# A change to a kernel

A Trainium2 kernel in Tile for eight cores. Each change is traced through the code before it is run; then its result is given, and at the end why.

## The inputs

From the reference program:

~~~python
kernel_name = 'mk_seq_postln_d2_jaxref_r8_37ae21'
~~~

The reference program's inputs, by name, type and shape, before any split over the cores:

~~~text
L0_attn_x: bfloat16 [4, 1024, 128]
L0_attn_t: bfloat16 [512, 128]
L0_ffn_w_shared_in: bfloat16 [128, 256]
L0_ffn_w_shared_out: bfloat16 [128, 128]
L0_ffn_w1_shared: bfloat16 [128, 256]
L0_ffn_w2: bfloat16 [8, 128, 128]
L0_ffn_w_gate: bfloat16 [128, 8]
L0_ffn_gate_bias: bfloat16 [8]
L1_attn_phazor: bfloat16 [128, 2]
L1_attn_phazor_init: bfloat16 [128, 2]
L1_attn_last_conv_re: bfloat16 [128]
L1_attn_last_conv_im: bfloat16 [128]
L1_ffn_w_shared_in: bfloat16 [128, 256]
L1_ffn_w_shared_out: bfloat16 [128, 128]
L1_ffn_w1_shared: bfloat16 [128, 256]
L1_ffn_w2: bfloat16 [8, 128, 128]
L1_ffn_w_gate: bfloat16 [128, 8]
L1_ffn_gate_bias: bfloat16 [8]
~~~

## The kernel

This version passes the check below.

~~~python
import concourse.bass as bass
from concourse import mybir
from concourse.replica_groups import get_dma_mask_from_physical, logical_to_physical_core_id, PhysicalAddress
bf16 = mybir.dt.bfloat16
f16 = mybir.dt.float16
f32 = mybir.dt.float32
Alu = mybir.AluOpType
Act = mybir.ActivationFunctionType
X_AX = mybir.AxisListType.X
SH = ("core_a", "core_b", "hbm")
EPS = 1e-5
def input_shard_spec():
    return {"L0_attn_x": (None, None, SH), "L0_attn_t": (None, SH)}
def kernel(tc, ins, outs):
    from contextlib import ExitStack
    with ExitStack() as st:
        _body(tc, ins, outs, st)
def _body(tc, ins, outs, st):
    nc = tc.nc
    out = outs[0]
    V, A, Gp, PE = nc.vector, nc.scalar, nc.gpsimd, nc.tensor
    cst = st.enter_context(tc.sbuf_pool(name="cst", bufs=1))
    wk = st.enter_context(tc.sbuf_pool(name="wk", bufs=2))
    dr = st.enter_context(tc.tile_pool(name="dr", bufs=1, space=bass.MemoryType.DRAM))
    ps = st.enter_context(tc.psum_pool(name="ps", bufs=1))
    def bank(name, tag, bufs, dt=f32):
        return ps.tile([128, 512], dt, name=name, tag=tag, bufs=bufs)
    def big(name):
        return bank(name, "big", 3)
    def acc_bank(name):
        return bank(name, "acc", 4)
    def tr_bank(name, dt=f32):
        return bank(name, "tr", 1, dt)
    def warm(dst, n):
        for _ in range(n):
            PE.matmul(dst, ident[:], wsrc, start=True, stop=True)
    st.enter_context(
        tc.manual_schedule(
            engines={mybir.EngineType.PE, mybir.EngineType.Activation, mybir.EngineType.DVE, mybir.EngineType.Pool}
        )
    )
    x_in, t_in = ins["L0_attn_x"], ins["L0_attn_t"]
    X = cst.tile([128, 4, 8, 16], bf16, name="X")
    TT = cst.tile([128, 640, 16], bf16, name="TT")
    tpad = dr.tile([256, 16], bf16, name="tpad")
    zt = cst.tile([128, 16], bf16, name="zt")
    praw = cst.tile([128, 6], bf16, name="praw")
    V.memset(zt[:], 0.0)
    def skew_ap(base, row0, nrows):
        a = base[row0 : row0 + 1, :]
        return bass.AP(a.tensor, a.offset, [[16, 64], [1, nrows * 16]])
    def flat(t):
        return t.rearrange("p u c -> p (u c)")
    W = []
    for L in ("L0_ffn", "L1_ffn"):
        d = {}
        d["win"] = cst.tile([128, 256], bf16, name=L + "win")
        d["w1"] = cst.tile([128, 256], bf16, name=L + "w1")
        d["wout"] = cst.tile([128, 128], bf16, name=L + "wout")
        d["w2"] = cst.tile([128, 8, 128], bf16, name=L + "w2")
        d["wg"] = cst.tile([128, 8], bf16, name=L + "wg")
        d["gb"] = cst.tile([1, 8], bf16, name=L + "gb")
        W.append(d)
    def load_small(q, L, d):
        q.dma_start(out=d["wg"][:], in_=ins[L + "_w_gate"][:, :])
        q.dma_start(out=d["w1"][:], in_=ins[L + "_w1_shared"][:, :])
        q.dma_start(out=d["win"][:], in_=ins[L + "_w_shared_in"][:, :])
        q.dma_start(out=d["gb"][:], in_=ins[L + "_gate_bias"][:].unsqueeze(0))
        q.dma_start(out=d["wout"][:], in_=ins[L + "_w_shared_out"][:, :])
    def load_w2(q, L, d):
        q.dma_start(out=d["w2"][:], in_=ins[L + "_w2"][:, :, :].rearrange("e h c -> h e c"))
    nc.sync.dma_start(out=X[:].rearrange("p b i c -> p (b i) c"), in_=x_in[:, :, :].rearrange("b (i j) c -> j (b i) c", j=128))
    nc.scalar.dma_start(out=tpad[192:256, :], in_=t_in[0:64, :])
    nc.sync.dma_start(out=flat(TT[0:64, 128:320, :]), in_=skew_ap(t_in, 1, 192))
    nc.scalar.dma_start(out=tpad[64:192, :], in_=zt[:])
    nc.sync.dma_start(out=flat(TT[0:64, 320:448, :]), in_=skew_ap(t_in, 193, 128))
    nc.scalar.dma_start(out=praw[:, 0:2], in_=ins["L1_attn_phazor"][:, :])
    nc.sync.dma_start(out=flat(TT[0:64, 448:576, :]), in_=skew_ap(t_in, 321, 128))
    nc.scalar.dma_start(out=tpad[0:64, :], in_=t_in[448:512, :])
    nc.sync.dma_start(out=flat(TT[0:64, 64:128, :]), in_=skew_ap(tpad, 129, 64))
    nc.sync.dma_start(out=flat(TT[0:64, 576:640, :]), in_=skew_ap(tpad, 1, 64))
    load_w2(nc.sync, "L0_ffn", W[0])
    load_small(nc.sync, "L0_ffn", W[0])
    nc.sync.dma_start(out=praw[:, 2:4], in_=ins["L1_attn_phazor_init"][:, :])
    nc.sync.dma_start(out=praw[:, 4:5], in_=ins["L1_attn_last_conv_re"][:].unsqueeze(1))
    nc.sync.dma_start(out=praw[:, 5:6], in_=ins["L1_attn_last_conv_im"][:].unsqueeze(1))
    flip = cst.tile([128, 128], bf16, name="flip")
    identb = cst.tile([128, 128], bf16, name="identb")
    ident = cst.tile([128, 128], f16, name="ident")
    wsrc = X[:].rearrange("p b i c -> p (b i c)")[:, 0:224]
    eps = cst.tile([128, 1], f32, name="eps")
    nhalf = cst.tile([128, 2], f32, name="nhalf")
    half = cst.tile([128, 1], f32, name="half")
    ones = cst.tile([1, 128], bf16, name="ones")
    iota = cst.tile([128, 512], f32, name="iota")
    scr = cst.tile([128, 1], f32, name="scr")
    for t, base, step in ((flip, -127, 1), (identb, 0, -1)):
        Gp.memset(t[:], 0.0)
        Gp.affine_select(
            out=t[:], in_=t[:], compare_op=Alu.not_equal, fill=1.0, base=base, pattern=[[step, 128]], channel_multiplier=1
        )
    Gp.memset(nhalf[:], -0.5)
    Gp.memset(half[:], 0.5)
    Gp.memset(eps[:], EPS)
    Gp.memset(ones[:], 1.0)
    A.activation(out=scr[:], in_=zt[:, 0:1], func=Act.Exp)
    a2s = cst.tile([128, 8, 64], f16, name="a2s")
    a2d = cst.tile([128, 8, 4, 16], f16, name="a2d")
    Kall = cst.tile([128, 8, 2], f32, name="Kall")
    Ks = cst.tile([128, 2], f32, name="Ks")
    x4 = cst.tile([128, 4, 128], bf16, name="x4")
    fin = cst.tile([128, 8, 4, 128], bf16, name="fin")
    cc = st.enter_context(tc.collective(replica_groups=[list(range(8))], shared_outs=[a2d[:], Kall[:], fin[:]], sems=6))
    s_a2a, s_k, *s_f = cc.sems
    Gp.tensor_copy(ident[:], identb[:])
    Gp.iota(iota[:], pattern=[[1, 512]], base=0, channel_multiplier=0, allow_small_or_imprecise_dtypes=True)
    sel = cst.tile([128, 8, 9], f32, name="sel")
    Gp.memset(sel[:], 0.0)
    for q in range(8):
        c = q - 1 if q % 2 else 8
        Gp.memset(sel[:, q, c : c + 1], 1.0)
    pf = cst.tile([128, 6], f32, name="pf")
    sm = cst.tile([128, 48], f32, name="sm")
    UB = cst.tile([128, 3, 17], f32, name="UB")
    UA = cst.tile([128, 3, 33], f32, name="UA")
    rt = cst.tile([128, 512], f32, name="rt")
    tmp = cst.tile([128, 2, 16], f32, name="tmp")
    msel = cst.tile([128, 9], f32, name="msel")
    def col(i, n=1):
        return sm[:, i : i + n]
    def stt(o, a, s, b, op0=Alu.mult, op1=Alu.add):
        return V.scalar_tensor_tensor(out=o, in0=a, scalar=s, in1=b, op0=op0, op1=op1)
    def ts(o, a, s, op=Alu.mult):
        return V.tensor_scalar(out=o, in0=a, scalar1=s, scalar2=None, op0=op)
    def table_head():
        V.tensor_copy(pf[:, 0:2], praw[:, 0:2])
        V.memset(UB[:, 0:3, 0:1], 0.0)
        V.tensor_mul(col(8, 2), pf[:, 0:2], pf[:, 0:2])
        V.memset(UA[:, 0:3, 0:1], 0.0)
        V.tensor_add(col(0), col(8), col(9))
        V.memset(UB[:, 1, 0:1], 1.0)
        V.memset(UA[:, 1, 0:1], 1.0)
        Gp.tensor_tensor(out=col(1), in0=col(0), in1=half[:], op=Alu.pow)
    def table_base1():
        ts(col(3), col(1), -1.0)
        V.reciprocal(col(2), col(1))
        A.activation(out=col(6), in_=col(1), func=Act.Exp, scale=-1.0)
        A.activation(out=rt[:], in_=iota[:], func=Act.Exp, scale=col(3))
        A.activation(out=scr[:], in_=zt[:, 0:1], func=Act.Silu)
    def table_base2():
        ts(UB[:, 1:3, 1], pf[:, 0:2], col(2))
    def power_step(P, k):
        ts(tmp[:, :, 0:k], P[:, 1:3, 1 : k + 1], P[:, 1, k : k + 1])
        h = (k + 1) // 2
        ts(P[:, 0, k - h + 1 : k + 1], P[:, 2, k - h + 1 : k + 1], -1.0)
        stt(P[:, 1:3, k + 1 : 2 * k + 1], P[:, 0:2, 1 : k + 1], P[:, 2, k : k + 1], tmp[:, :, 0:k])
    XF = cst.tile([128, 4, 8, 16], bf16, name="XF")
    pxf = tr_bank("pxf")
    PE.matmul(pxf[:], flip[:], X[:].rearrange("p b i c -> p b (i c)"), start=True, stop=True)
    pc = acc_bank("pc")
    PE.matmul(
        pc[:].rearrange("p (c f) -> p f c", c=16),
        identb[:],
        X[:].rearrange("p b i c -> p (b i) c"),
        start=True,
        stop=False,
        skip_group_check=True,
    )
    def conv_copy(d):
        hi = 128 * d + 128 if d < 4 else 576
        V.tensor_copy(flat(TT[64:128, 128 * d : hi, :]), flat(TT[0:64, 128 * d + 64 : hi + 64, :]))
    def conv_mm(d, last=False):
        for c in range(16):
            PE.matmul(
                pc[:].rearrange("p (c b i) -> p c b i", c=16, b=4)[:, c, :, d:8],
                TT[:, 128 * d : 128 + 128 * d, c],
                XF[:, :, 0 : 8 - d, c],
                start=False,
                stop=(last and c == 15),
                skip_group_check=True,
            )
    V.memset(TT[0:64, 0:64, :], 0.0)
    V.memset(TT[64:128, 576:640, :], 0.0)
    pid = nc.vector.partition_id()
    V.tensor_copy(msel[:], sel[:, bass.ds(pid, 1), :].rearrange("p a b -> p (a b)"))
    xfv = XF[:].rearrange("p b i c -> p (b i c)")
    V.tensor_copy(xfv, pxf[:])
    conv_copy(1)
    conv_mm(1)
    conv_copy(2)
    conv_mm(2)
    table_head()
    conv_copy(3)
    conv_mm(3)
    table_base1()
    table_base2()
    conv_copy(0)
    conv_mm(0)
    power_step(UB, 1)
    conv_copy(4)
    conv_mm(4, True)
    power_step(UB, 2)
    power_step(UB, 4)
    power_step(UB, 8)
    V.tensor_copy(UA[:, 1:3, 1], UB[:, 1:3, 16])
    ts(UB[:, 0, 9:17], UB[:, 2, 9:17], -1.0)
    pcv = pc[:].rearrange("p (c f) -> p f c", c=16)
    a2v = a2s[:].rearrange("p h (i c) -> p (h i) c", c=16)
    A.copy(a2v, pcv)
    inc = cc.remote_dma_broadcast_einops(
        a2d[:].rearrange("p q i c -> p q (i c)"), a2s[:], remote_sem=s_a2a, rearrange="R p S f -> S p R f"
    )
    cc.wait_inc(s_a2a, inc, acquire=[a2d[:]])
    for nm in ("w2", "wg", "w1", "win", "gb", "wout"):
        t = W[1][nm]
        Gp.memset(t[:, 0, 0:1] if nm == "w2" else t[:, 0:1], 0.0)
    load_w2(nc.sync, "L1_ffn", W[1])
    load_small(nc.sync, "L1_ffn", W[1])
    for k in (1, 2, 4):
        power_step(UA, k)
    CS = cst.tile([128, 2, 512], f16, name="CS")
    PQ = cst.tile([128, 2, 512], f16, name="PQ")
    E = cst.tile([128, 2, 512], f16, name="E")
    M = cst.tile([128, 2, 2, 256], f32, name="M")
    def table_half(h):
        def v(t):
            return t.rearrange("p k (a b) -> p k a b", b=16)
        tk = slice(256 * h, 256 * h + 256)
        ar, ai = (UA[:, k, 16 * h : 16 * h + 16].unsqueeze(2).to_broadcast([128, 16, 16]) for k in (1, 2))
        for k in range(2):
            br, bi = (UB[:, k + q, 0:16].unsqueeze(1).to_broadcast([128, 16, 16]) for q in (1, 0))
            Gp.tensor_mul(v(M[:, 0])[:, k], ar, br)
            Gp.tensor_mul(v(M[:, 1])[:, k], ai, bi)
            Gp.tensor_add(CS[:, k, tk], M[:, 0, k, :], M[:, 1, k, :])
    def table_e(k):
        Gp.tensor_mul(E[:, k, :], CS[:, k, :], rt[:])
    phr, phim = pf[:, 2:3], pf[:, 3:4]
    Dg = cst.tile([128, 3, 128], f16, name="Dg")
    def table_k():
        Gp.tensor_copy(KM[:, 0, 0:2], Ak)
        Gp.tensor_scalar(out=KM[:, 1, 0:1], in0=Ak[:, 1:2], scalar1=-1.0, scalar2=None, op0=Alu.mult)
        Gp.tensor_copy(KM[:, 1, 1:2], Ak[:, 0:1])
        Gp.tensor_copy(KT[:, 0, 2:3], Bk[:, 0:1])
        Gp.tensor_scalar(out=KT[:, 1, 2:3], in0=Bk[:, 1:2], scalar1=-1.0, scalar2=None, op0=Alu.mult)
        Gp.tensor_scalar(out=ll[:, 1:2], in0=ll[:, 1:2], scalar1=-1.0, scalar2=None, op0=Alu.mult)
        Gp.tensor_tensor(out=KP[:, :, 8], in0=ll, in1=msel[:, 8:9].to_broadcast([128, 2]), op=Alu.mult)
    def table_pq():
        for k, (x, y) in enumerate(((0, 2), (1, 0))):
            q = big("pq")
            PE.matmul(q[:], Dg[:, 0, :], CS[:, k, :], start=True, stop=False)
            PE.matmul(q[:], Dg[:, 1 if k else 2, :], CS[:, 1 - k, :], start=False, stop=True)
            A.copy(PQ[:, k, :], q[:])
    lam, ll, l512, t512, Ak, Bk = col(12, 3), col(16, 2), col(20, 3), col(24, 3), col(28, 2), col(30, 2)
    KM = cst.tile([128, 2, 3], f32, name="KM")
    KT = cst.tile([128, 2, 3], f32, name="KT")
    KP = cst.tile([128, 2, 9], f32, name="KP")
    K = cst.tile([128, 2], f32, name="K")
    def cmul(o, p, wr, wi, t):
        return [lambda: ts(col(t, 2), p[:, 1:3], wr), lambda: stt(o, p[:, 0:2], wi, col(t, 2))]
    def ua_steps():
        q = []
        for k in (8, 16):
            a, b, c = (slice(1, k + 1), slice(k // 2 + 1, k + 1), slice(k + 1, 2 * k + 1))
            q += [
                lambda k=k, a=a: ts(tmp[:, :, 0:k], UA[:, 1:3, a], UA[:, 1, k : k + 1]),
                lambda b=b: ts(UA[:, 0, b], UA[:, 2, b], -1.0),
                lambda k=k, a=a, c=c: stt(UA[:, 1:3, c], UA[:, 0:2, a], UA[:, 2, k : k + 1], tmp[:, :, 0:k]),
            ]
        return q + [lambda: ts(UA[:, 0, 17:33], UA[:, 2, 17:33], -1.0)]
    fill = [
        *ua_steps()[0:3],
        lambda: V.tensor_copy(pf[:, 2:6], praw[:, 2:6]),
        lambda: ts(lam, UB[:, 0:3, 1], col(6)),
        *ua_steps()[3:],
        *cmul(ll, lam, pf[:, 4:5], pf[:, 5:6], 34),
        lambda: ts(t512, UA[:, 0:3, 32], col(6)),
        lambda: ts(l512, t512, rt[:, 511:512]),
        *cmul(Ak, t512, phr, phim, 36),
        *cmul(Bk, l512, ll[:, 0:1], ll[:, 1:2], 38),
    ]
    def gap(n=1):
        for _ in range(n):
            if fill:
                fill.pop(0)()
    class Stats:
        def __init__(self, views, sq=False):
            self.views, self.n, self.sq = views, len(views), sq
            self.mv = wk.tile([128, 2, 2], f32, name="mv", tag="mv", bufs=6)
            self.rs = wk.tile([128, 2], f32, name="rs", tag="rs", bufs=6)
            self.ve = wk.tile([128, 2], f32, name="ve", tag="ve", bufs=6)
            self.bs = []
        def bn(self):
            for v in self.views:
                bs = wk.tile([128, 6], f32, name="bs", tag="bs", bufs=8)
                V.bn_stats(out=bs[:], in_=v)
                self.bs.append(bs)
        def ag(self):
            for i, bs in enumerate(self.bs):
                V.bn_aggr(out=self.mv[:, i, :], in_=bs[:])
        def fin(self):
            n = self.n
            if self.sq:
                A.activation(out=self.ve[:, 0:n], in_=self.mv[:, 0:n, 1], func=Act.Sqrt, bias=eps[:])
                return
            ts(self.ve[:, 0:n], self.mv[:, 0:n, 1], EPS, Alu.add)
            Gp.tensor_tensor(out=self.rs[:, 0:n], in0=self.ve[:, 0:n], in1=nhalf[:, 0:n], op=Alu.pow)
        def rec(self):
            if self.sq:
                V.reciprocal(self.rs[:, 0 : self.n], self.ve[:, 0 : self.n])
        def __getitem__(self, i):
            if i >= self.n:
                raise IndexError
            return self.views[i], self.mv[:, i, 0:1], self.rs[:, i : i + 1]
    def ln_stats(views):
        a, b = Stats(views[0:2]), Stats(views[2:4])
        a.bn()
        gap()
        a.ag()
        gap()
        a.fin()
        b.bn()
        gap()
        b.ag()
        gap()
        b.fin()
        return a, b
    def ln_norm(s, o, on_act=False):
        v, m, r = s
        if on_act:
            nb = wk.tile([128, 1], f32, name="nb", tag="nb", bufs=5)
            stt(nb[:], m, -1.0, r, op1=Alu.mult)
            A.activation(out=o, in_=v, func=Act.Identity, scale=r, bias=nb[:])
        else:
            V.tensor_scalar(out=o, in0=v, scalar1=m, scalar2=r, op0=Alu.subtract, op1=Alu.mult)
    def tr_tile():
        b = tr_bank("tr")
        return b[:, 0:256].bitcast(f16), b[:, 288:512]
    def tr_half(xn, h, pt):
        for i in (2 * h, 2 * h + 1):
            PE.transpose(pt[:, 128 * i : 128 * i + 128], xn[:, i, :], ident[:])
    def transpose_half(xn, xT, h, pt):
        tk = slice(256 * h, 256 * h + 256)
        tr_half(xn, h, pt)
        A.copy(xT[:, tk], pt[:, tk])
    def tiles(t):
        return [t[:, i, :] for i in range(4)]
    class Ffn:
        def __init__(self, xn, xT, w):
            self.xn, self.xT, self.w = xn, xT, w
            self.hs, self.p, self.g = [], [], []
            self.acc, self.zs, self.zw = [None] * 4, [None] * 4, [None] * 4
        def up_mm(self, p, h, c):
            tk = slice(256 * h, 256 * h + 256)
            for k, nm in enumerate(("w1", "win")):
                PE.matmul(p[:, 256 * k : 256 * k + 256], self.w[nm][:, c : c + 128], self.xT[:, tk], start=True, stop=True)
        def bias(self):
            pl = acc_bank("pl")[:, 0:16].rearrange("p (i e) -> p i e", e=8)
            PE.matmul(
                pl, ones[:], self.w["gb"][:].unsqueeze(1).to_broadcast([1, 2, 8]), start=True, stop=False, skip_group_check=True
            )
            return pl
        def up_a(self, h, pl):
            pa = big("pa")
            self.up_mm(pa, h, 0)
            for i in range(2):
                PE.matmul(
                    pl[:, i, :],
                    self.xT[:, 256 * h + 128 * i : 256 * h + 128 * i + 128],
                    self.w["wg"][:],
                    start=False,
                    stop=True,
                    skip_group_check=True,
                )
            sg = wk.tile([128, 512], f16, name="sg", tag="sg")
            A.activation(out=sg[:], in_=pa[:], func=Act.Silu)
            self.p.append([sg, pl])
        def up_b(self, h):
            pb = acc_bank("pb")
            self.up_mm(pb, h, 128)
            self.p[h].append(pb)
        def gate(self, h):
            hd = wk.tile([128, 2, 256], f16, name="hd", tag="hd")
            sg, _, pb = self.p[h]
            V.tensor_tensor(out=hd[:].rearrange("p k t -> p (k t)"), in0=pb[:], in1=sg[:], op=Alu.mult)
            self.hs.append(hd)
        def route(self, h):
            def g(name, n=8, dt=f32):
                return wk.tile([128, 2, n], dt, name=name, tag=name, bufs=3)
            m8, D, Th, dn, Ex, Mk, Wm = (g(n) for n in ("m8", "D", "Th", "dn", "Ex", "Mk", "Wm"))
            sx, rx, wd = g("sx", 1), g("rx", 1), g("wd", 8, f16)
            self.g.append(wd)
            pl, b2 = self.p[h][1], [128, 2, 8]
            first = [
                lambda: V.max(out=m8[:, 0, :], in_=pl[:, 0, :]),
                lambda: V.max(out=m8[:, 1, :], in_=pl[:, 1, :]),
                lambda: V.tensor_tensor(out=D[:], in0=pl, in1=m8[:, :, 0:1].to_broadcast(b2), op=Alu.subtract),
                lambda: V.tensor_tensor(out=Mk[:], in0=pl, in1=m8[:, :, 1:2].to_broadcast(b2), op=Alu.is_ge),
            ]
            def tanh():
                A.activation(out=Th[:], in_=D[:], func=Act.Tanh, scale=0.5)
            second = [
                lambda: V.tensor_scalar(out=dn[:], in0=Th[:], scalar1=-1.0, scalar2=1.0, op0=Alu.mult, op1=Alu.add),
                lambda: V.reciprocal(dn[:], dn[:]),
                lambda: stt(Ex[:], Th[:], 1.0, dn[:], op0=Alu.add, op1=Alu.mult),
                lambda: V.tensor_reduce(out=sx[:, :, 0], in_=Ex[:], axis=X_AX, op=Alu.add),
                lambda: V.tensor_tensor(out=Wm[:], in0=Ex[:], in1=Mk[:], op=Alu.mult),
                lambda: V.reciprocal(rx[:], sx[:]),
                lambda: V.tensor_tensor(out=wd[:], in0=Wm[:], in1=rx[:].to_broadcast(b2), op=Alu.mult),
            ]
            return first, tanh, second
        def down(self, i, direct=()):
            h, j = divmod(i, 2)
            self.zs[i] = []
            for k in range(2):
                zs = wk.tile([128, 128, 4], bf16, name="zs", tag="zs", bufs=8)
                z = big("z")
                PE.matmul(
                    z[:], self.hs[h][:, 0, 128 * j : 128 * j + 128], self.w["w2"][:, 4 * k : 4 * k + 4, :], start=True, stop=True
                )
                zv = z[:].rearrange("p (e c) -> p e c", e=4)
                if k in direct:
                    self.zs[i].append(zv.rearrange("p e c -> p c e"))
                else:
                    A.copy(zs[:].rearrange("p c e -> p e c"), zv)
                    self.zs[i].append(zs[:])
            self.zw[i] = [None, None]
        def weigh(self, i, k, eng=V):
            zw = wk.tile([128, 128, 4], bf16, name="zw", tag="zw", bufs=8)
            wd = self.g[i // 2][:, i % 2, 4 * k : 4 * k + 4]
            eng.tensor_tensor(
                out=zw[:], in0=self.zs[i][k], in1=wd.unsqueeze(1).to_broadcast([128, 128, 4]), op=Alu.mult
            )
            self.zw[i][k] = zw
        def summ(self, i):
            h, j = divmod(i, 2)
            a = acc_bank("acc")[:, 0:128]
            PE.matmul(a, self.hs[h][:, 1, 128 * j : 128 * j + 128], self.w["wout"][:], start=True, stop=False)
            PE.matmul(a, ident[:], self.xn[:, i, :], start=False, stop=False)
            for e in range(8):
                PE.matmul(a, ident[:], self.zw[i][e // 4][:, :, e % 4], start=False, stop=(e == 7))
            self.acc[i] = a
    def zip_emit(a, b):
        a, b = list(a), list(b)
        while a or b:
            for q in (a, b):
                if q:
                    q.pop(0)()
                else:
                    gap()
    def ffn_mid(f, xn, xT, sA, sB, tr):
        pt, wr = tr
        pl = f.bias()
        for i in range(2):
            ln_norm(sA[i], xn[:, i, :])
        transpose_half(xn, xT, 0, pt)
        f.up_a(0, pl)
        for i in range(2):
            ln_norm(sB[i], xn[:, 2 + i, :])
        gap(4)
        tr_half(xn, 1, pt)
        f.up_b(0)
        ra, ta, sa = f.route(0)
        ra[0]()
        ra[1]()
        V.tensor_copy(xT[:, 256:512], pt[:, 256:512])
        ra[2]()
        ra[3]()
        ta()
        gap()
        f.gate(0)
        f.up_a(1, f.bias())
        f.up_b(1)
        f.down(0)
        rb, tb, sb = f.route(1)
        zip_emit(sa, rb)
        tb()
        f.gate(1)
        for i in range(1, 4):
            f.down(i)
        return sb
    def ffn_back(f, sb, xo, wr, sq=False, mid=lambda: None):
        st_ = [None] * 4
        def weigh(i, k):
            f.weigh(i, k)
        if sq:
            A.activation(out=scr[:], in_=eps[:], func=Act.Sqrt)
        def acc(i):
            f.summ(i)
            st_[i] = Stats([f.acc[i]], sq)
        weigh(0, 0)
        sb[0]()
        weigh(0, 1)
        acc(0)
        sb[1]()
        weigh(1, 0)
        sb[2]()
        weigh(1, 1)
        acc(1)
        for u in sb[3:]:
            u()
            gap()
        st_[0].bn()
        weigh(2, 0)
        st_[0].ag()
        gap()
        st_[0].fin()
        weigh(2, 1)
        acc(2)
        st_[1].bn()
        weigh(3, 0)
        st_[1].ag()
        gap()
        st_[1].fin()
        weigh(3, 1)
        acc(3)
        st_[0].rec()
        ln_norm(st_[0][0], xo[0], True)
        st_[2].bn()
        gap()
        st_[2].ag()
        st_[1].rec()
        ln_norm(st_[1][0], xo[1], True)
        mid()
        st_[2].fin()
        st_[3].bn()
        gap()
        st_[3].ag()
        gap()
        st_[3].fin()
        st_[2].rec()
        ln_norm(st_[2][0], xo[2], False)
        return st_[3]
    x1 = cst.tile([128, 4, 128], f16, name="x1")
    x1T = cst.tile([128, 512], f16, name="x1T")
    x2 = cst.tile([128, 4, 128], f16, name="x2")
    x2T = cst.tile([128, 512], f16, name="x2T")
    def q3(t):
        return t.rearrange("p (q c) -> p q c", c=16)
    a2v = [a2d[:, :, i, :] for i in range(4)]
    tr = tr_tile()
    warm(tr[1], 28)
    f = Ffn(x1, x1T, W[0])
    sA, sB = ln_stats(a2v)
    table_half(0)
    sb = ffn_mid(f, x1, x1T, sA, sB, tr)
    table_half(1)
    tr2 = []
    def mid():
        tr2.extend(tr_tile())
        transpose_half(x2, x2T, 0, tr2[0])
        warm(tr2[1], 2)
    s3 = ffn_back(f, sb, tiles(x2), tr[1], False, mid)
    pt, wr = tr2
    AA = cst.tile([128, 2, 512], f16, name="AA")
    G = cst.tile([128, 2, 512], f16, name="G")
    Y = cst.tile([128, 2, 512], f16, name="Y")
    def rotate(h):
        tk = slice(256 * h, 256 * h + 256)
        V.tensor_tensor(out=AA[:, :, tk], in0=CS[:, :, tk], in1=x2T[:, tk].unsqueeze(1).to_broadcast([128, 2, 256]), op=Alu.mult)
    def scan(h, k):
        tk = slice(256 * h, 256 * h + 256)
        V.tensor_tensor_scan(
            out=G[:, k, tk],
            data0=col(6).to_broadcast([128, 256]),
            data1=AA[:, k, tk],
            initial=(G[:, k, 255:256] if h else 0.0),
            op0=Alu.mult,
            op1=Alu.add,
        )
    def back(h):
        tk = slice(256 * h, 256 * h + 256)
        V.tensor_mul(Y[:, :, tk], G[:, :, tk], PQ[:, :, tk])
    for k, c in enumerate((phr, phim)):
        A.activation(out=Dg[:, k, :], in_=ident[:], func=Act.Copy, scale=c)
    A.activation(out=Dg[:, 2, :], in_=Dg[:, 1, :], func=Act.Copy, scale=-1.0)
    ln_norm(s3[0], x2[:, 3, :])
    rotate(0)
    transpose_half(x2, x2T, 1, pt)
    table_pq()
    table_k()
    for k in range(2):
        table_e(k)
    acc3 = [acc_bank("l1acc")[:, 0:128] for i in range(4)]
    def tv(t, i):
        h, j = divmod(i, 2)
        return t[:, 256 * h + j : 256 * h + 256 : 2]
    def acc_y(h):
        for i in (2 * h, 2 * h + 1):
            for k in range(2):
                PE.matmul(acc3[i], tv(Y[:, k, :], i), ident[:], start=False, stop=False)
    for i, a in enumerate(acc3):
        PE.matmul(a, tv(x2T, i), ident[:], start=True, stop=False)
    warm(wr, 10)
    scan(0, 0)
    scan(0, 1)
    rotate(1)
    scan(1, 0)
    scan(1, 1)
    V.tensor_tensor(
        out=KT[:, :, 0:2], in0=KM[:, :, 0:2], in1=G[:, :, 511].unsqueeze(1).to_broadcast([128, 2, 2]), op=Alu.mult
    )
    back(0)
    V.tensor_reduce(out=Ks[:], in_=KT[:], axis=X_AX, op=Alu.add)
    inc = cc.remote_dma_broadcast_einops(Kall[:], Ks[:], remote_sem=s_k, repeat="R p f -> S p R f")
    cc.wait_inc(s_k, inc, acquire=[Kall[:]])
    back(1)
    acc_y(0)
    acc_y(1)
    warm(wr, 4)
    V.tensor_tensor(
        out=KP[:, :, 0:8],
        in0=Kall[:].rearrange("p r f -> p f r"),
        in1=msel[:, 0:8].unsqueeze(1).to_broadcast([128, 2, 8]),
        op=Alu.mult,
    )
    V.tensor_reduce(out=K[:], in_=KP[:], axis=X_AX, op=Alu.add)
    dK = cst.tile([128, 2, 128], f16, name="dK")
    for k in range(2):
        ts(dK[:, k, :], ident[:], K[:, k : k + 1])
    x3 = cst.tile([128, 4, 128], f16, name="x3")
    x3T = cst.tile([128, 512], f16, name="x3T")
    tr = tr_tile()
    for i, a in enumerate(acc3):
        for k in range(2):
            PE.matmul(a, tv(E[:, k, :], i), dK[:, k, :], start=False, stop=(k == 1))
    warm(tr[1], 14)
    f = Ffn(x3, x3T, W[1])
    sA, sB = ln_stats(acc3)
    sb = ffn_mid(f, x3, x3T, sA, sB, tr)
    ov = out[:, :, :].rearrange("b s c -> (b s c)").rearrange("(r h p f) -> p r h f", r=8, h=2, p=128)
    s3 = ffn_back(f, sb, tiles(x4), tr[1], True)
    s3.rec()
    ln_norm(s3[0], x4[:, 3, :])
    def phys(k):
        return PhysicalAddress.from_phys(logical_to_physical_core_id(k))
    for arm in tc.SwitchCoreId([mybir.EngineType.Pool, mybir.EngineType.SP], n=128):
        rank = arm.logical % 8
        chip = [phys(arm.logical - rank + q) for q in range(8)]
        masks = [get_dma_mask_from_physical(q.phys, chip[0].phys) for q in chip]
        for i in range(4):
            cc.remote_dma(
                fin[:, rank, i, :],
                x4[:, i, :],
                remote_sem=s_f[i],
                pid=chip[0].pnc,
                routing_id=chip[0].rid,
                dma_engine_mask=masks[rank],
            )
            if rank == 0:
                cc.wait_inc(s_f[i], sum(bin(m).count("1") for m in masks), acquire=[fin[:, :, i, :]])
                if i % 2:
                    nc.sync.dma_start(
                        out=ov[:, :, i // 2, :], in_=fin[:, :, i - 1 : i + 1, :].rearrange("p r i c -> p r (i c)")
                    )
~~~

## The check

Each version is built for the chip and then run in the instruction-level simulator with its race detector on. The run must end, and the outputs must be finite and agree with the reference within bounds. A version can fail by a data race, a semaphore race, a deadlock, NaN or inf, wrong values, a read of memory that it has not written, or a refusal by the build. The simulator fills memory that was never written with NaN and refuses most reads of bytes that still belong to an earlier tile. Tile gives a tile its slot at its first write; tiles of one tag take their slots in the order in which the code first writes them, while other ready work may be reordered; a deadlock over slots is found when the kernel is built.

## Change 1, to the kernel above

~~~diff
--- before.py
+++ after.py
@@ -89,7 +89,6 @@
     ident = cst.tile([128, 128], f16, name="ident")
     wsrc = X[:].rearrange("p b i c -> p (b i c)")[:, 0:224]
     eps = cst.tile([128, 1], f32, name="eps")
-    nhalf = cst.tile([128, 2], f32, name="nhalf")
     half = cst.tile([128, 1], f32, name="half")
     ones = cst.tile([1, 128], bf16, name="ones")
     iota = cst.tile([128, 512], f32, name="iota")
@@ -99,7 +98,6 @@
         Gp.affine_select(
             out=t[:], in_=t[:], compare_op=Alu.not_equal, fill=1.0, base=base, pattern=[[step, 128]], channel_multiplier=1
         )
-    Gp.memset(nhalf[:], -0.5)
     Gp.memset(half[:], 0.5)
     Gp.memset(eps[:], EPS)
     Gp.memset(ones[:], 1.0)
@@ -146,7 +144,6 @@
         V.reciprocal(col(2), col(1))
         A.activation(out=col(6), in_=col(1), func=Act.Exp, scale=-1.0)
         A.activation(out=rt[:], in_=iota[:], func=Act.Exp, scale=col(3))
-        A.activation(out=scr[:], in_=zt[:, 0:1], func=Act.Silu)
     def table_base2():
         ts(UB[:, 1:3, 1], pf[:, 0:2], col(2))
     def power_step(P, k):
@@ -207,6 +204,7 @@
     pcv = pc[:].rearrange("p (c f) -> p f c", c=16)
     a2v = a2s[:].rearrange("p h (i c) -> p (h i) c", c=16)
     A.copy(a2v, pcv)
+    A.activation(out=scr[:], in_=eps[:], func=Act.Sqrt)
     inc = cc.remote_dma_broadcast_einops(
         a2d[:].rearrange("p q i c -> p q (i c)"), a2s[:], remote_sem=s_a2a, rearrange="R p S f -> S p R f"
     )
@@ -222,12 +220,12 @@
     PQ = cst.tile([128, 2, 512], f16, name="PQ")
     E = cst.tile([128, 2, 512], f16, name="E")
     M = cst.tile([128, 2, 2, 256], f32, name="M")
-    def table_half(h):
+    def table_half(h, ks=(0, 1)):
         def v(t):
             return t.rearrange("p k (a b) -> p k a b", b=16)
         tk = slice(256 * h, 256 * h + 256)
         ar, ai = (UA[:, k, 16 * h : 16 * h + 16].unsqueeze(2).to_broadcast([128, 16, 16]) for k in (1, 2))
-        for k in range(2):
+        for k in ks:
             br, bi = (UB[:, k + q, 0:16].unsqueeze(1).to_broadcast([128, 16, 16]) for q in (1, 0))
             Gp.tensor_mul(v(M[:, 0])[:, k], ar, br)
             Gp.tensor_mul(v(M[:, 1])[:, k], ai, bi)
@@ -268,10 +266,10 @@
             ]
         return q + [lambda: ts(UA[:, 0, 17:33], UA[:, 2, 17:33], -1.0)]
     fill = [
-        *ua_steps()[0:3],
+        *ua_steps()[0:6],
         lambda: V.tensor_copy(pf[:, 2:6], praw[:, 2:6]),
         lambda: ts(lam, UB[:, 0:3, 1], col(6)),
-        *ua_steps()[3:],
+        *ua_steps()[6:],
         *cmul(ll, lam, pf[:, 4:5], pf[:, 5:6], 34),
         lambda: ts(t512, UA[:, 0:3, 32], col(6)),
         lambda: ts(l512, t512, rt[:, 511:512]),
@@ -283,11 +281,11 @@
             if fill:
                 fill.pop(0)()
     class Stats:
-        def __init__(self, views, sq=False):
-            self.views, self.n, self.sq = views, len(views), sq
+        def __init__(self, views):
+            self.views, self.n = views, len(views)
             self.mv = wk.tile([128, 2, 2], f32, name="mv", tag="mv", bufs=6)
             self.rs = wk.tile([128, 2], f32, name="rs", tag="rs", bufs=6)
-            self.ve = wk.tile([128, 2], f32, name="ve", tag="ve", bufs=6)
+            self.sd = wk.tile([128, 2], f32, name="sd", tag="sd", bufs=6)
             self.bs = []
         def bn(self):
             for v in self.views:
@@ -299,31 +297,30 @@
                 V.bn_aggr(out=self.mv[:, i, :], in_=bs[:])
         def fin(self):
             n = self.n
-            if self.sq:
-                A.activation(out=self.ve[:, 0:n], in_=self.mv[:, 0:n, 1], func=Act.Sqrt, bias=eps[:])
-                return
-            ts(self.ve[:, 0:n], self.mv[:, 0:n, 1], EPS, Alu.add)
-            Gp.tensor_tensor(out=self.rs[:, 0:n], in0=self.ve[:, 0:n], in1=nhalf[:, 0:n], op=Alu.pow)
+            A.activation(out=self.sd[:, 0:n], in_=self.mv[:, 0:n, 1], func=Act.Sqrt, bias=eps[:])
         def rec(self):
-            if self.sq:
-                V.reciprocal(self.rs[:, 0 : self.n], self.ve[:, 0 : self.n])
+            V.reciprocal(self.rs[:, 0 : self.n], self.sd[:, 0 : self.n])
         def __getitem__(self, i):
             if i >= self.n:
                 raise IndexError
             return self.views[i], self.mv[:, i, 0:1], self.rs[:, i : i + 1]
-    def ln_stats(views):
+    def ln_stats(views, xn):
         a, b = Stats(views[0:2]), Stats(views[2:4])
         a.bn()
         gap()
         a.ag()
-        gap()
         a.fin()
         b.bn()
-        gap()
+        a.rec()
         b.ag()
-        gap()
         b.fin()
-        return a, b
+        for i in range(2):
+            ln_norm(a[i], xn[:, i, :])
+        b.rec()
+        gap()
+        A.activation(out=scr[:], in_=eps[:], func=Act.Silu)
+        for i in range(2):
+            ln_norm(b[i], xn[:, 2 + i, :])
     def ln_norm(s, o, on_act=False):
         v, m, r = s
         if on_act:
@@ -341,9 +338,10 @@
     def transpose_half(xn, xT, h, pt):
         tk = slice(256 * h, 256 * h + 256)
         tr_half(xn, h, pt)
-        A.copy(xT[:, tk], pt[:, tk])
+        V.tensor_copy(xT[:, tk], pt[:, tk])
     def tiles(t):
         return [t[:, i, :] for i in range(4)]
+    SIDE = ((0, 1), (1, 1), (2, 1))
     class Ffn:
         def __init__(self, xn, xT, w):
             self.xn, self.xT, self.w = xn, xT, w
@@ -378,10 +376,12 @@
             pb = acc_bank("pb")
             self.up_mm(pb, h, 128)
             self.p[h].append(pb)
-        def gate(self, h):
+        def gate(self, h, parts=1):
             hd = wk.tile([128, 2, 256], f16, name="hd", tag="hd")
             sg, _, pb = self.p[h]
-            V.tensor_tensor(out=hd[:].rearrange("p k t -> p (k t)"), in0=pb[:], in1=sg[:], op=Alu.mult)
+            hv, n = hd[:].rearrange("p k t -> p (k t)"), 512 // parts
+            for c in range(0, 512, n):
+                V.tensor_tensor(out=hv[:, c : c + n], in0=pb[:, c : c + n], in1=sg[:, c : c + n], op=Alu.mult)
             self.hs.append(hd)
         def route(self, h):
             def g(name, n=8, dt=f32):
@@ -447,16 +447,14 @@
                     q.pop(0)()
                 else:
                     gap()
-    def ffn_mid(f, xn, xT, sA, sB, tr):
+    def ffn_mid(f, xn, xT, views, tr, side=lambda: None):
         pt, wr = tr
         pl = f.bias()
-        for i in range(2):
-            ln_norm(sA[i], xn[:, i, :])
+        ln_stats(views, xn)
         transpose_half(xn, xT, 0, pt)
         f.up_a(0, pl)
-        for i in range(2):
-            ln_norm(sB[i], xn[:, 2 + i, :])
-        gap(4)
+        gap(1)
+        side()
         tr_half(xn, 1, pt)
         f.up_b(0)
         ra, ta, sa = f.route(0)
@@ -467,7 +465,9 @@
         ra[3]()
         ta()
         gap()
-        f.gate(0)
+        gap(3)
+        f.gate(0, 2)
+        side()
         f.up_a(1, f.bias())
         f.up_b(1)
         f.down(0)
@@ -478,15 +478,14 @@
         for i in range(1, 4):
             f.down(i)
         return sb
-    def ffn_back(f, sb, xo, wr, sq=False, mid=lambda: None):
+    def ffn_back(f, sb, xo, wr, side, mid=lambda: None):
         st_ = [None] * 4
         def weigh(i, k):
-            f.weigh(i, k)
-        if sq:
-            A.activation(out=scr[:], in_=eps[:], func=Act.Sqrt)
+            f.weigh(i, k, Gp if (i, k) in side else V)
+        A.activation(out=scr[:], in_=eps[:], func=Act.Sqrt)
         def acc(i):
             f.summ(i)
-            st_[i] = Stats([f.acc[i]], sq)
+            st_[i] = Stats([f.acc[i]])
         weigh(0, 0)
         sb[0]()
         weigh(0, 1)
@@ -540,17 +539,17 @@
     tr = tr_tile()
     warm(tr[1], 28)
     f = Ffn(x1, x1T, W[0])
-    sA, sB = ln_stats(a2v)
-    table_half(0)
-    sb = ffn_mid(f, x1, x1T, sA, sB, tr)
-    table_half(1)
+    side = [lambda: table_half(1, (0,)), lambda: table_half(0)]
+    sb = ffn_mid(f, x1, x1T, a2v, tr, lambda: side.pop()())
     tr2 = []
     def mid():
         tr2.extend(tr_tile())
         transpose_half(x2, x2T, 0, tr2[0])
         warm(tr2[1], 2)
-    s3 = ffn_back(f, sb, tiles(x2), tr[1], False, mid)
+    s3 = ffn_back(f, sb, tiles(x2), tr[1], SIDE, mid)
+    s3.rec()
     pt, wr = tr2
+    table_half(1, (1,))
     AA = cst.tile([128, 2, 512], f16, name="AA")
     G = cst.tile([128, 2, 512], f16, name="G")
     Y = cst.tile([128, 2, 512], f16, name="Y")
@@ -625,10 +624,9 @@
             PE.matmul(a, tv(E[:, k, :], i), dK[:, k, :], start=False, stop=(k == 1))
     warm(tr[1], 14)
     f = Ffn(x3, x3T, W[1])
-    sA, sB = ln_stats(acc3)
-    sb = ffn_mid(f, x3, x3T, sA, sB, tr)
+    sb = ffn_mid(f, x3, x3T, acc3, tr)
     ov = out[:, :, :].rearrange("b s c -> (b s c)").rearrange("(r h p f) -> p r h f", r=8, h=2, p=128)
-    s3 = ffn_back(f, sb, tiles(x4), tr[1], True)
+    s3 = ffn_back(f, sb, tiles(x4), tr[1], SIDE)
     s3.rec()
     ln_norm(s3[0], x4[:, 3, :])
     def phys(k):
~~~

### Trace

1. Hunks in order.
- `nhalf` goes, both tile and memset.
- `table_base1` loses the dummy Silu on `scr`.
- A dummy Sqrt into `scr` from `eps` follows `A.copy(a2v, pcv)`.
- `table_half` takes `ks`, touching `CS`, `M`, `UA`, `UB`.
- `fill` moves the k=16 steps ahead of the `pf` copy.
- `Stats` loses `sq`; tag `ve` becomes `sd`. Every instance uses an ACT Sqrt and a DVE reciprocal.
- `ln_stats` now also normalises into `xn`.
- `transpose_half` evacuates the tr bank on DVE instead of ACT.
- `SIDE` sends three weigh calls to Pool.
- `gate` may split in two.
- `ffn_mid` runs statistics after `f.bias()`, with new gap counts and a `side` hook.
- `ffn_back` takes `side`.
- The callers change: `s3.rec()` and `table_half(1, (1,))` are added.

2. Does a removed name survive? `nhalf` was read only in the old `fin`, and `self.ve` only in `fin` and `rec`; both are rewritten. `sq` leaves `Stats` and `ffn_back`, and both calls pass `SIDE` in that position. `sA`, `sB` have no remaining reader. `ln_stats` calls `ln_norm`, defined further down the same body, but the call happens after that definition has executed. All names resolve.

3. Dummy Sqrt: `eps` is written by `Gp.memset(eps[:], EPS)` earlier, and `scr` is only a scratch column. The Silu dummy in `ln_stats` reads the same tile. The removed Silu produced nothing read elsewhere. The ScalarE table loads are placed before the activations that need them, so these dummies affect time only.

4. Are the `UA` columns ready when `table_half(0)` is traced? Power steps 1, 2, 4 fill columns up to 8. Columns 9..16 come from fill items 1 to 3. In layer 0 the pops are: one after `a.bn()`, one after `b.rec()`, one from `gap(1)`. That makes exactly three, so `stt(UA[:, 1:3, c], ...)` with c = 9..16 precedes the first `side()`. `side.pop()` takes the last list element, `lambda: table_half(0)`, reading columns 0..15. The third pop closes it, with no spare.

5. Does the second hook have columns 16..31? After `ta()` there is `gap()` and `gap(3)`, making seven pops. Items 4, 5, 6 are the k=16 group, because `*ua_steps()[0:6]` now leads. Item 6 writes columns 17..32; column 16 came with item 3. `table_half(1, (0,))` reads rows 1 and 2 of columns 16..31. Ready. `tmp` is not reused between items 4 and 6.

6. `UB` for the halves: k=0 uses rows 1 and 0, k=1 uses rows 2 and 1, columns 0..15. Row 0 gets column 0 by memset, 1..8 from the power steps (1, 2, 3..4, 5..8), and 9..16 from the explicit `ts`. All are written before layer 0.

7. Is `fill` drained before its results are read? It holds 6+2+1+2+2+2+2 = 17 items. Seven are gone; `zip_emit(sa, rb)` with lengths 7 and 4 pops three (10); `sb[3:]` pops four (14); the gaps after `st_[0].ag()`, `st_[1].ag()` and `st_[2].bn()` reach 17. `Dg`, `table_k` and the scans come later. Within the list, item 7 fills `pf[:, 2:6]` before the `ll` products, item 9 fills `UA` row 0 columns 17..32 before `t512` reads column 32, and `l512` precedes `Bk`.

8. `CS` readers: `rotate(0)`, `rotate(1)`, `table_pq` and `table_e` follow `table_half(1, (1,))` in the text. Calls now cover (half 0, k 0 and 1), (half 1, k 0), (half 1, k 1), so every `CS` element is written. `M` reuse is an ordinary dependency on one engine that Tile tracks.

9. Reciprocals: is any `rs` read unwritten? In `ln_stats`, `a.rec()` and `b.rec()` each precede their norms, and `sd` is written by `fin` before. In `ffn_back` `st_[0]`, `st_[1]`, `st_[2]` have `rec()` before their norms. The returned `st_[3]` gets `s3.rec()` in both layers, the layer-0 one newly added before `ln_norm(s3[0], x2[:, 3, :])`. A single-view instance writes column 0 and reads column 0. Value: 1/sqrt(var+eps) equals the removed pow(-0.5). The Trainium skill measured sqrt on [1,2) at up to 58 ULP, well below f16 resolution.

10. Small pools: six `Stats` per layer against six slots of `mv`, `rs`, `sd`; layer 1's first reuses layer 0's first, whose norms are long traced. `bs` needs eight per layer against eight.

11. Acc banks, where a deadlock could arise. In layer 1 `f.bias()` is issued first and needs the bank of `acc3[0]`, still to be read by `bn` and `ln_norm(a[0])`. PE stops there. DVE then needs `b.bn()` before `a.rec()`, hence all four `acc3` groups, whose matmuls are earlier on PE. ACT needs only `mv` and `eps`. Nothing in that chain waits for PE beyond the bias. After `ln_norm` of tile 0 the bank frees; `pb` takes `acc3[1]`, the next `pl` `acc3[2]`, then `acc3[3]`. All are freed by the four norms. No cycle. In layer 0 the views are SBUF and `pc` is already copied out.

12. Tr bank with the DVE copy: `tr_half(xn, 1, pt)` on PE must follow the copy of half 0, which follows transposes that need only the norms of tiles 0 and 1. In `mid()`, the DVE copy waits for transposes behind `acc(3)`, whose `zw` inputs were issued earlier on DVE and Pool, and for `x2` tiles 0 and 1 from ACT with `rs` already computed. The DVE work after it, `st_[3].bn()`, is not needed by those. The copy reads f16 from PSUM, which the PSUM page allows for VectorE in any dtype.

13. Pool weigh: are operands legal? GpSimd may not touch PSUM. `direct` is empty in every call of `down`, so `zs` is always the SBUF tile from `A.copy`; `wd` and `zw` are SBUF. Pairs (0,1), (1,1) use `g[0]`, written by `sa`; (2,1) uses `g[1]`, written by `sb[6]` before that call. Each `zw` first write has a fresh slot of eight in layer 0; layer 1 waits on finished layer-0 matmuls. Pool's earlier work depends only on previously issued DVE items.

14. `gate(0, 2)`: n = 256, chunks 0..255 and 256..511 cover all of `hd`. The same bank is read by one engine.

15. Weighing. No new read lacks its writer, no slot wait closes on itself, and the cross-engine orders come from Tile's tracked tiles. The riskiest access is `table_half(0)` reading `UA` columns 9..15, closed by the third pop at `gap(1)`. Next is the layer-1 bias waiting for `acc3[0]`, closed by the chain in step 11. The forecast is that the version passes.

Verdict before the run: it passes the check (chance of passing: 89 in 100).

### Result

The version passed the check.

## Why change 1 passed

A near version read memory that it had not written, or went out of bounds:

~~~text
concourse.bass_interp.WorkerFailure: Worker process crashed during simulation: 1 (exit code 1), 4 (exit code 1), 6 (exit code 1), 8 (exit code 1)
Worker 1 raised RuntimeError: Attempt to read data for sbuf tensor UA_188 (id: 40) accessed memory that's partially uninitialized
(The other workers' errors are in this exception's `raised`, and on stderr.)
~~~

From that version to this one:

~~~diff
--- before.py
+++ after.py
@@ -267,8 +267,8 @@
         return q + [lambda: ts(UA[:, 0, 17:33], UA[:, 2, 17:33], -1.0)]
     fill = [
-        *ua_steps()[0:3],
+        *ua_steps()[0:6],
         lambda: V.tensor_copy(pf[:, 2:6], praw[:, 2:6]),
         lambda: ts(lam, UB[:, 0:3, 1], col(6)),
-        *ua_steps()[3:],
+        *ua_steps()[6:],
         *cmul(ll, lam, pf[:, 4:5], pf[:, 5:6], 34),
         lambda: ts(t512, UA[:, 0:3, 32], col(6)),
@@ -454,6 +454,6 @@
         transpose_half(xn, xT, 0, pt)
         f.up_a(0, pl)
+        gap(1)
         side()
-        gap(3)
         tr_half(xn, 1, pt)
         f.up_b(0)
@@ -466,5 +466,7 @@
         ta()
         gap()
+        gap(3)
         f.gate(0, 2)
+        side()
         f.up_a(1, f.bias())
         f.up_b(1)
@@ -538,5 +540,6 @@
     warm(tr[1], 28)
     f = Ffn(x1, x1T, W[0])
-    sb = ffn_mid(f, x1, x1T, a2v, tr, lambda: [table_half(0), table_half(1, (0,))])
+    side = [lambda: table_half(1, (0,)), lambda: table_half(0)]
+    sb = ffn_mid(f, x1, x1T, a2v, tr, lambda: side.pop()())
     tr2 = []
     def mid():
~~~

The delicate place is the Pool read of `UA` in `table_half`. The `fill` lambdas write `UA` columns 9 to 32, and they are emitted only when `gap` pops them. A read emitted before its writer has nothing to wait for.

In the passing version, pops one and two are in `ln_stats`. `gap(1)` is the third and emits the `stt` for columns 9 to 16, so `table_half(0)` reads columns 0 to 15 fully written. After `ta()`, `gap()` and `gap(3)` make seven pops. `*ua_steps()[0:6]` puts the columns 17 to 32 writer sixth, ahead of the second `side()`, which reads 16 to 31.

The near version put `side()` before its `gap(3)`, so only two pops had run. Columns 0 to 8 of rows 1 and 2 were written and 9 to 15 were not. The message says "UA_188" is "partially uninitialized"; this fits the `table_half(0)` read, which the hook calls first and which finds 0 to 8 written and 9 to 15 not; the same hook's `table_half(1, (0,))` would have met 16 to 31 wholly unwritten. The message names no instruction.

Seven pops alone would not have sufficed with the old list: its eighth item writes 17 to 32 (not run). The deciding rule, no read of unwritten memory, comes from the message; the pop counts come from the code.

On a chip. No chip run of this version is shown, and a pass in the simulator leaves that open.

The trace in hindsight. Steps 4 and 5 decided it: three pops, then seven, recounted and correct, as is step 7's total of 17.

Step 13 has one false statement: "Pool's earlier work depends only on previously issued DVE items". `weigh(0, 1)` runs on Pool before `weigh(1, 1)` and reads `zs`, which `A.copy` writes on ScalarE. Those copies are emitted earlier in `down`, so no cycle follows.

Step 12 has a slip as well: it says that the `zw` inputs of `acc(3)` come from DVE and Pool, but `SIDE` holds no pair of tile 3, so both are written on DVE. The order it argues for is unchanged.

The run settles steps 11 and 12: neither the acc nor the tr slots deadlock in this build.

To carry over. When a helper that reads a table is moved among calls that emit queued work one item at a time, count the pops before each read and match them to the list position of the item that writes the highest column read.
